# Two-layer decoder with attention, cross-attention, a state-space layer and expert feed-forwards

A Trainium2 kernel in raw Bass, and a series of changes to it. Each change is traced through the code, then its result is given.

The kernel runs a two-layer decoder on one core, with one instruction stream per engine and hand-placed semaphores between them. In the first self-attention, step `n` handles one sequence: PE forms masked scores in `bank[n % 3]`, VectorE subtracts the row maximum into `Es`, ScalarE takes the exponential, PE transposes the probabilities, ScalarE copies them to `PTs`, PE multiplies them with the values, and VectorE divides by the row sums in `normalise`. Each stage raises a counting semaphore (`a_scores`, `a_sub`, `a_exp`, `a_tr`, `a_trc`, `a_pv`, `a_norm`), and the next stage waits for its own step number. The Pool engine builds constants such as `causal` and `perm`, makes one slice of `KB` and half of `VD`, and issues the weight DMAs for later stages. The eight PSUM banks are reused throughout, so a wait must separate any two engines that use the same bank and 32-partition quadrant.

## The inputs

The reference program's inputs, by name, type and shape:

~~~text
x: float32 [16, 64, 128]
ctx_768: float32 [16, 64, 96]
mask_BxS2_bk0: bool [16, 64]
L0_attn_qkv_kernel: float32 [128, 384]
L0_attn_qkv_bias: float32 [1, 384]
L0_xattn_Wq: float32 [128, 128]
L0_xattn_bq: float32 [128]
L0_xattn_Wk: float32 [96, 128]
L0_xattn_bk: float32 [128]
L0_xattn_Wv: float32 [96, 128]
L0_xattn_bv: float32 [128]
L0_ffn_gate_w: float32 [8, 128]
L0_ffn_w1: float32 [8, 128, 128]
L0_ffn_b1: float32 [8, 128]
L0_ffn_w2: float32 [8, 128, 128]
L0_ffn_b2: float32 [8, 128]
L0_ffn_w3: float32 [8, 128, 128]
L0_ffn_b3: float32 [8, 128]
L0_ffn_sw1: float32 [128, 128]
L0_ffn_sb1: float32 [128]
L0_ffn_sw2: float32 [128, 128]
L0_ffn_sb2: float32 [128]
L0_ffn_sw3: float32 [128, 128]
L0_ffn_sb3: float32 [128]
L1_attn_A: float32 [32, 32]
L1_attn_B: float32 [32, 128]
L1_attn_C: float32 [128, 32]
L1_attn_gamma: float32 [128]
L1_attn_beta: float32 [128]
L1_xattn_W_q: float32 [128, 512]
L1_xattn_W_k: float32 [96, 512]
L1_xattn_W_v: float32 [96, 512]
L1_xattn_W_o: float32 [512, 128]
L1_xattn_b_o: float32 [128]
L1_ffn_Wg: float32 [128, 8]
L1_ffn_W1: float32 [8, 128, 256]
L1_ffn_W2: float32 [8, 256, 128]
~~~

## The kernel

This version passes the check below. Parts that the changes do not touch are left out, as marked.

~~~python
import concourse.bass as bass
from concourse import mybir
from contextlib import ExitStack
def decoder_kernel(nc: bass.Bass, w, out):
    fp32 = mybir.dt.float32
    bf16 = mybir.dt.bfloat16
    int32 = mybir.dt.int32
    uint8 = mybir.dt.uint8
    ALU = mybir.AluOpType
    ACT = mybir.ActivationFunctionType
    AX = mybir.AxisListType
    B, S, D = w["x"].shape
    DC = w["ctx_768"].shape[2]
    P = 128
    NT = B * S // P
    N = B * S
    HALF = N // 2
    EPS = 1e-5
    CH, HD = 16, 8
    GT = S // CH
    NPAIR = S // (2 * GT)
    VW = 2 * HD + 1
    VN = 2 * VW
    ATTN_SCALE = 1.0 / (2.0 * D) ** 0.5
# ... lines 25 to 27 left out
    NHP = H1 // 2
# ... lines 29 to 31 left out
    CAP = N // E1
    NS = 32
    BQ = P // NS
    ROUNDS = 6
    CLAMP = 1.0e6
    BITS, STEP = 30, 2
    NC = 2 ** STEP - 1
    HT = NT // 2
    HB = B // 2
    ctx = ExitStack()
    with ctx:
        def sb(name, shape, dt=fp32):
            return ctx.enter_context(nc.sbuf_tensor(name, shape, dt))
        def sem(name):
            return ctx.enter_context(nc.semaphore(name))
        def per_row(ap, n):
            return ap.unsqueeze(2).broadcast_to([ap.shape[0], ap.shape[1], n])
        def per_col(ap, n):
            return ap.unsqueeze(1).broadcast_to([ap.shape[0], n, ap.shape[1]])
        bank = [ctx.enter_context(nc.psum_tensor(f"bank{i}", [P, 512], fp32)) for i in range(8)]
        X = sb("X", [P, NT, D])
        XN = sb("XN", [P, NT, D])
        XT = sb("XT", [P, N])
# ... lines 55 to 57 left out
        CTX = sb("CTX", [P, NT, DC])
        CTXT = sb("CTXT", [DC, N])
# ... lines 60 to 80 left out
        BT = sb("BT", [P, NS])
        CT = sb("CT", [P, BQ, D])
# ... lines 83 to 95 left out
        KH = Wb[:, 0:N].rearrange("p (c n t) -> p n c t", c=CH, t=GT)
        VH = Wb[:, N:2 * N].rearrange("p (c n t) -> p n c t", c=CH, t=GT)
        QA = Wb[:, 2 * N:4 * N].rearrange("p (n g a) -> p n g a", g=2, a=S)
# ... lines 99 to 101 left out
        CTXTM = maskf[0:DC, :]
        QKVT = sb("QKVT", [P, 3, N])
        big = sb("big", [P, 16 * N])
        VD = big[:, 0:2 * N].rearrange("p (n r a) -> p n r a", r=2, a=S)
        KB = big[:, 8 * N:].rearrange("p (a n k) -> p a n k", a=NPAIR, k=S)
# ... lines 107 to 110 left out
        QH = V2[:, :, :].rearrange("p c s -> p (c s)").rearrange("p (c n t) -> p n c t", c=CH, t=GT)
        VB = B * NPAIR * VW
        VP = VB
# ... lines 114 to 117 left out
        OT = sb("OT", [P, N])
# ... lines 119 to 149 left out
        ST = sb("ST", [P, 2, 2, S])
        GA = QKVT[:, 2, :].rearrange("p (t d) -> p t d", d=D)
        GB = XN[:, :, :]
        nanm = QKVT[:, 1, :].bitcast(int32).rearrange("p (t d) -> p t d", d=D)
        qkv_d = [nc.dram_tensor(f"{name}_scratch", [P, N], fp32).ap() for name in ("q", "k", "v")]
        o_d = nc.dram_tensor("o_scratch", [2, P, HALF], fp32).ap()
        def pair_of(name):
            return [sem(f"{name}_a"), sem(f"{name}_b")]
# ... lines 158 to 264 left out
        r_psum = sem("r_psum")
        r_sub = sem("r_sub")
        r_exp = sem("r_exp")
        r_hit = sem("r_hit")
        r_cnt = sem("r_cnt")
        r_eq = sem("r_eq")
        r_pre = sem("r_pre")
        m_up = sem("m_up")
        m_gelu = sem("m_gelu")
        m_down = sem("m_down")
        m_ys = sem("m_ys")
        m_done = sem("m_done")
        st_out = sem("st_out")
        block = ctx.enter_context(nc.Block())
        def half(h):
            return slice(h * HALF, (h + 1) * HALF)
        def tiles(h):
            return slice(h * HT, (h + 1) * HT)
        def kv_bank(j):
            return 2 + j % 4 if j < 8 else j % 4
        SEARCH = BITS // STEP
        @block.sync
        def _(sp):
            def tokens(ap):
                return ap.rearrange("b s d -> (b s) d").rearrange("(t p) d -> p t d", p=P)
            for h in range(2):
                sp.dma_start(X[:, tiles(h), :], tokens(w["x"])[:, tiles(h), :]).then_inc(ld_x[h], 16)
            sp.dma_start(Wqkv[:, :], w["L0_attn_qkv_kernel"]).then_inc(ld_qkv, 16)
            sp.dma_start(vecs[0:3, :].rearrange("s (c e) -> s c e", e=HD),
                         w["L0_attn_qkv_bias"].rearrange("o (c s e) -> (o s) c e", s=3, e=HD)).then_inc(ld_vecs, 16)
            for row, name in ((3, "L0_xattn_bq"), (4, "L0_xattn_bk"), (13, "L0_ffn_sb1"), (22, "L0_ffn_sb3")):
                sp.dma_start(vecs[row:row + 1, :], w[name].unsqueeze(0)).then_inc(ld_vecs, 16)
            for row, name in ((5, "L0_ffn_b1"), (14, "L0_ffn_b3"), (23, "L0_ffn_gate_w")):
                sp.dma_start(vecs[row:row + 8, :], w[name]).then_inc(ld_vecs, 16)
            sp.dma_start(CTX[:, :, :], tokens(w["ctx_768"])).then_inc(ld_ctx, 16)
            sp.dma_start(Wk0[:, :], w["L0_xattn_Wk"]).then_inc(ld_x0, 16)
            sp.dma_start(Wv0[:, :], w["L0_xattn_Wv"]).then_inc(ld_x0, 16)
            sp.dma_start(Wq0[:, :], w["L0_xattn_Wq"]).then_inc(ld_x0, 16)
            def by_head(s):
                return qkv_d[s].rearrange("(c e) (h x) -> e h c x", e=HD, x=S).rearrange("e h c x -> (e h) c x")
            for s, copied, stored in ((1, k_copied, st_k), (0, q_copied, st_q), (2, v_copied, st_v)):
                sp.wait_ge(copied, 2)
                sp.dma_start(qkv_d[s], QKVT[:, s, :]).then_inc(stored, 16)
            for s, stored, dst, loaded in ((1, st_k, Wb[:, 0:N], ld_kh),
                                           (0, st_q, V2[:, :, :].rearrange("p c s -> p (c s)"), ld_qh),
                                           (2, st_v, Wb[:, N:2 * N], ld_vh)):
                sp.wait_ge(stored, 16)
                sp.dma_start(dst.rearrange("p (c x) -> p c x", x=S), by_head(s)).then_inc(loaded, 16)
            for h in range(2):
                sp.wait_ge(o_act[h], 1)
# ... lines 315 to 332 left out
        def _(pool):
# ... lines 334 to 336 left out
            nc.gpsimd.affine_select(out=ident[:, :], in_=ident[:, :], compare_op=ALU.not_equal, fill=1.0, base=0,
                                    pattern=[[-1, P]], channel_multiplier=1).then_inc(c_ident, 1)
            nc.gpsimd.memset(Apow[:, 0, 0, :], 0.0).then_inc(c_azero, 1)
            nc.gpsimd.memset(att[:, 0:VP], 0.0).then_inc(c_fill, 1)
            nc.gpsimd.memset(CT[:, :, :], 0.0).then_inc(c_fill, 1)
            nc.gpsimd.memset(causal[:, :, :], 0.0).then_inc(c_fill, 1)
            pool.wait_ge(xn_ready[1], HT)
            pool.dma_start(bv0[:, :], w["L0_xattn_bv"].partition_broadcast(P)).then_inc(ld_bv, 16)
            pool.dma_start(masku[:, :], w["mask_BxS2_bk0"].rearrange("b s -> (b s)").partition_broadcast(P)
                           ).then_inc(ld_mask, 16)
            nc.gpsimd.memset(trib[:, :], 1.0).then_inc(c_fill, 1)
            nc.gpsimd.iota(jconst[:, :, :], pattern=[[1, NC], [0, E1]], base=1, channel_multiplier=0).then_inc(c_misc, 1)
            nc.gpsimd.memset(onesb[:, :], 1.0).then_inc(c_misc, 1)
            pool.wait_ge(c_ident, 1)
            nc.gpsimd.tensor_copy(perm[:, :].rearrange("k (g c t) -> k g c t", g=2, c=CH),
                                  ident[:, :].rearrange("k (g t c) -> k g c t", g=2, c=CH)).then_inc(c_misc, 1)
            for e in range(E0):
                nc.gpsimd.memset(em8[:, :, e], float(e - E0)).then_inc(c_misc, 1)
            nc.gpsimd.memset(comb[:, :, E0], 1.0).then_inc(c_misc, 1)
            pool.wait_ge(c_fill, 4)
            for g2 in range(2):
                pool.wait_ge(c_misc, 4 + E0 + g2)
                part = causal[g2 * S:(g2 + 1) * S, :, :].rearrange("p a (c t) -> p a c t", t=GT)
                nc.gpsimd.affine_select(out=part, in_=part, compare_op=ALU.is_ge, fill=-1.0e38, base=0,
                                        pattern=[[0, NPAIR], [-1, CH], [-CH, GT]], channel_multiplier=1).then_inc(c_misc, 1)
            pool.wait_ge(c_misc, 4 + E0 + 2)
            nc.gpsimd.affine_select(out=trib[:, :], in_=trib[:, :], compare_op=ALU.is_gt, fill=0.0, base=0,
                                    pattern=[[1, P]], channel_multiplier=-1).then_inc(c_misc, 1)
            for p2 in range(2):
                pool.wait_ge(c_misc, 4 + E0 + 3 + p2)
                nc.gpsimd.memset(Vb[p2 * S:(p2 + 1) * S, :, :, p2, 2 * HD], 1.0).then_inc(c_misc, 1)
            pool.wait_ge(c_misc, 4 + E0 + 2 + 1 + 2)
            pool.wait_ge(c_heads, 1)
            pool.wait_ge(ld_kh, 16)
            nc.gpsimd.tensor_scalar(KB[:, NPAIR - 1, :, :].rearrange("p n (c t) -> p n c t", t=GT), KH,
                                    pairs[:, NPAIR - 1:NPAIR], None, ALU.mult).then_inc(kb_pool, 1)
            pool.wait_ge(kb_pool, 1)
            pool.wait_ge(ld_vh, 16)
            nc.gpsimd.tensor_copy(VD[:, :, 0, :].rearrange("p n (c t) -> p n c t", t=GT), VH).then_inc(vd_pool, 1)
            pool.wait_ge(vd_pool, 1)
            for dst, name, one in ((W1a, "L0_ffn_w1", "L0_ffn_sw1"), (W3a, "L0_ffn_w3", "L0_ffn_sw3"),
                                   (W2a, "L0_ffn_w2", "L0_ffn_sw2")):
                pool.dma_start(dst[:, 0:E0, :], w[name].rearrange("e d f -> d e f")).then_inc(ld_f0, 16)
                pool.dma_start(dst[:, E0, :], w[one]).then_inc(ld_f0, 16)
            pool.dma_start(b2a[0:E0, :], w["L0_ffn_b2"]).then_inc(ld_f0, 16)
            pool.dma_start(b2a[E0:E0 + 1, :], w["L0_ffn_sb2"].unsqueeze(0)).then_inc(ld_f0, 16)
            pool.dma_start(Wk1[:, :], w["L1_xattn_W_k"]).then_inc(ld_x1, 16)
            pool.dma_start(Wv1[:, :], w["L1_xattn_W_v"]).then_inc(ld_x1, 16)
            pool.dma_start(Wq1[:, :], w["L1_xattn_W_q"]).then_inc(ld_x1, 16)
            pool.dma_start(Wo1[:, :, :], w["L1_xattn_W_o"].rearrange("(h p) d -> p h d", p=P)).then_inc(ld_x1, 16)
            for dst, name in ((gamma, "L1_attn_gamma"), (beta, "L1_attn_beta"), (bo, "L1_xattn_b_o")):
                pool.dma_start(dst[:, :], w[name].partition_broadcast(P)).then_inc(ld_rows, 16)
            pool.dma_start(Wg[:, :], w["L1_ffn_Wg"]).then_inc(ld_rows, 16)
            for h in range(2):
                pool.wait_ge(b_added[h], 1)
                pool.wait_ge(xn_ready[h], 3 * HT)
                for e in range(E0 + 1):
                    i = (E0 + 1) * h + e
# ... lines 395 to 409 left out
        C_MISC = 4 + E0 + 2 + 1 + 2
        @block.tensor
        def _(pe):
            mm = nc.tensor.matmul
            def transpose_xn(n, h, b):
                pe.wait_ge(xn_ready[h], HT * (n + 1))
# ... lines 416 to 419 left out
                for t in range(HT):
                    last = nc.tensor.transpose(bank[b][:, t * P:(t + 1) * P], XN[:, h * HT + t, :], ident[:, :])
                last.then_inc(xt_psum[h], 1)
            pe.wait_ge(c_ident, 1)
            pe.wait_ge(ld_vecs, 128)
            nc.tensor.transpose(bank[4][:, 0:31], vecs[:, :], ident[0:31, 0:31]).then_inc(prep_psum, 1)
            pe.wait_ge(c_wp, 1)
            pe.wait_ge(prep_act, 1)
            for h in range(2):
                transpose_xn(0, h, h)
                pe.wait_ge(xt_ready[h], 1)
                for i, s in enumerate((1, 0, 2)):
                    mm(bank[2 + 3 * h + i][:, :], Wp[:, s, :], XT[:, half(h)], start=True, stop=True
                       ).then_inc(p_psum[h], 1)
            pe.wait_ge(ld_ctx, 16)
            for h in range(2):
                pe.wait_ge(xt_ready[h], 1)
                for t in range(HT):
                    last = nc.tensor.transpose(bank[h][0:DC, t * P:(t + 1) * P], CTX[:, HT * h + t, :], ident[:, :])
                last.then_inc(prep_psum, 1)
            pe.wait_ge(ld_ssm, 144)
            pe.wait_ge(k_copied, 1)
            nc.tensor.transpose(bank[2][:, 0:NS], Bn[:, :], ident[0:NS, 0:NS])
            nc.tensor.transpose(bank[2][:, NS:NS + P], Cn[:, :, :].rearrange("p q n -> p (q n)"), ident[:, :])
            nc.tensor.transpose(bank[2][:, NS + P:NS + 2 * P], Apow[:, 0, 0, :], ident[:, :]).then_inc(prep_psum, 1)
            pe.wait_ge(ld_x0, 48)
            pe.wait_ge(prep_act, 3)
            for h in range(2):
                mm(bank[h][:, :], Wk0[:, :], CTXT[:, half(h)], start=True, stop=True).then_inc(prep_psum, 1)
            pe.wait_ge(q_copied, 2)
            pe.wait_ge(v_copied, 2)
            for h in range(2):
                for t in range(HT):
                    last = mm(bank[6 + h][:, t * P:(t + 1) * P], CTXT[:, (HT * h + t) * P:(HT * h + t + 1) * P],
                              Wv0[:, :], start=True, stop=True)
                last.then_inc(v0_psum, 1)
            def transpose_values(g):
                if g == 0:
                    pe.wait_ge(vd_pool, 1)
                    pe.wait_ge(vd_act, 1)
                if g == 2:
                    pe.wait_ge(v0_ready, 2)
                for i in range(4):
                    last = nc.tensor.transpose(bank[4 + g][:, i * P:(i + 1) * P],
                                               VD[:, 4 * g + i, :, :].rearrange("p r a -> p (r a)"), ident[:, :])
                last.then_inc(v2_psum, 1)
            def scores(n):
                if n == 0:
                    pe.wait_ge(c_misc, C_MISC)
                    pe.wait_ge(prep_act, 5)
                    pe.wait_ge(pow_ready, 1)
                if n >= 3:
                    pe.wait_ge(a_sub, n - 2)
                dst = bank[n % 3]
                mm(dst[:, :], perm[:, :], causal[:, :, :].rearrange("p a k -> p (a k)"), start=True, stop=False)
                if n == 0:
                    pe.wait_ge(kb_dve, 4)
                    pe.wait_ge(kb_act, 3)
                    pe.wait_ge(kb_pool, 1)
                    pe.wait_ge(qa_dve, 2)
                mm(dst[:, :], QA[:, n, :, :].rearrange("p g a -> p (g a)"), KB[:, :, n, :], start=False, stop=True).then_inc(a_scores, 1)
            def transpose_probs(n):
                pe.wait_ge(a_exp, n + 1)
                if n >= 1:
                    pe.wait_ge(a_trc, n)
                for p4 in range(4):
                    last = nc.tensor.transpose(bank[3][:, p4 * P:(p4 + 1) * P],
                                               Es[:, n % 3, p4 * P:(p4 + 1) * P], ident[:, :])
                last.then_inc(a_tr, 1)
            def weigh_values(n):
                pe.wait_ge(a_trc, n + 1)
                if n == 0:
                    pe.wait_ge(vb_act, 4)
                    pe.wait_ge(vb_dve, 4)
                if n >= 2:
                    pe.wait_ge(a_norm, n - 1)
                for p4 in range(4):
                    first = (4 * n + p4) * 2 * VW
                    last = mm(bank[4 + n % 2][:, p4 * VN:(p4 + 1) * VN],
                              PTs[:, n % 2, p4 * P:(p4 + 1) * P], att[:, first:first + VN], start=True, stop=True)
                last.then_inc(a_pv, 1)
            def outputs_by_feature(h):
                pe.wait_ge(a_norm, HB * (h + 1))
                if h == 0:
                    pe.wait_ge(pow_ready, ROUNDS)
                for pair in range(NPAIR):
                    last = nc.tensor.transpose(bank[(6, 0)[h] + pair // 4][0:S, (pair % 4) * P:(pair % 4 + 1) * P],
                                               Opos[:, h, pair, :, :].rearrange("p e b -> p (e b)"), ident[:, :])
                    if pair % 4 == 3:
                        last.then_inc(o_psum[h], 1)
            def power(r):
                pe.wait_ge(pow_ready, r)
                if r == 1:
                    pe.wait_ge(vb_dve, 4)
                mm(bank[7][:, 0:P], Apow[:, r - 1, 1, :], Apow[:, r - 1, 0, :], start=True, stop=True)
                mm(bank[7][:, P:2 * P], Apow[:, r - 1, 0, :], Apow[:, r - 1, 1, :], start=True, stop=True
                   ).then_inc(pow_psum, 1)
            def outputs_by_token(h):
# ... lines 518 to 522 left out
                for t in range(HT):
                    last = nc.tensor.transpose(bank[6][:, t * P:(t + 1) * P],
                                               OT[:, (h * HT + t) * P:(h * HT + t + 1) * P], ident[:, :])
                last.then_inc(x_psum[h], 1)
            def cross0_q(h):
                pe.wait_ge(xt_ready[h], 2)
                mm(bank[6][:, :], Wq0[:, :], XT[:, half(h)], start=True, stop=True).then_inc(b_q[h], 1)
            def cross0_scores(h):
                pe.wait_ge(b_qc[h], 1)
                pe.wait_ge(prep_act, 5)
                for i in range(HB):
                    u, o, r, b = i // 4, (i // 2) % 2, i % 2, h * HB + i
                    last = mm(bank[6][o * S:(o + 1) * S, (2 * u + r) * S:(2 * u + r + 1) * S],
                              Q0T[:, b * S:(b + 1) * S], K0T[:, b * S:(b + 1) * S], start=True, stop=True)
                last.then_inc(b_scores[h], 1)
            def cross0_transpose(h):
                pe.wait_ge(b_prob[h], 1)
                for u in range(2):
                    last = nc.tensor.transpose(bank[6][:, u * P:(u + 1) * P],
                                               E0s[:, h * HALF + u * P:h * HALF + (u + 1) * P], ident[:, :])
                last.then_inc(b_tr[h], 1)
# ... lines 544 to 559 left out
            def gate_transpose(h):
                pe.wait_ge(g_comb[h], 1)
                for t in range(HT):
                    last = nc.tensor.transpose(bank[7][0:E0 + 1, t * P:(t + 1) * P], comb[:, h * HT + t, :],
                                               ident[:, :])
                last.then_inc(g_combt[h], 1)
            def up0_first(h, e):
# ... lines 567 to 574 left out
                if i >= 2:
                    pe.wait_ge(f_silu, i - 1)
                mm(bank[i % 2][:, :], W1a[:, e, :], XT[:, half(h)], start=True, stop=True).then_inc(f_h1, 1)
            def up0_third(h, e):
                i = (E0 + 1) * h + e
                if i >= 2:
                    pe.wait_ge(f_h, i - 1)
                mm(bank[2 + i % 2][:, :], W3a[:, e, :], XT[:, half(h)], start=True, stop=True).then_inc(f_h3, 1)
            def up0(h, e):
                up0_first(h, e)
                up0_third(h, e)
# ... lines 586 to 622 left out
            def widen(h, r):
                k = 2 ** r
                pe.wait_ge(s_state[h], r + 1)
                dst = bank[7][:, 0:2 * S].rearrange("p (b s) -> p b s", s=S)[:, :, k:S]
                mm(dst, Apow[:, r, 1, :], ST[:, h, :, 0:S - k], start=False, stop=(r == ROUNDS - 1),
                   skip_group_check=True).then_inc(s_psum[h], 1)
            def read_out(h):
                pe.wait_ge(s_state[h], ROUNDS + 1)
                if h == 1:
                    pe.wait_ge(s_gelu[0], 1)
                mm(bank[6][:, :], ST[:, h, :, :].rearrange("p b s -> p (b s)"),
                   CT[:, :, :].rearrange("p q d -> p (q d)"), start=True, stop=True).then_inc(s_y[h], 1)
            def queries1(h, i):
                if i == 0:
# ... lines 637 to 718 left out
            def count(i):
                pe.wait_ge(r_hit, i + 1)
                mm(bank[6][:, 0:NC * E1 * NT], onesb[:, :], hit[:, :, :].rearrange("p a t -> p (a t)"),
                   start=True, stop=True).then_inc(r_cnt, 1)
            def count_next(rounds):
                i = next(rounds, None)
                if i is not None:
                    count(i)
                if i == SEARCH:
                    prefix()
# ... lines 729 to 863 left out
        def _(act):
            AF = nc.scalar.activation
            def copy_xt(n, h, b):
                act.wait_ge(xt_psum[h], n + 1)
                AF(XT[:, half(h)], bank[b][:, :], ACT.Copy).then_inc(xt_ready[h], 1)
            act.wait_ge(c_azero, 1)
            for q in range(BQ):
# ... lines 871 to 875 left out
            AF(Wp[:, :, :].rearrange("d s (c e) -> d c s e", e=HD),
               Wqkv[:, :].rearrange("d (c s e) -> d c s e", s=3, e=HD), ACT.Copy).then_inc(c_wp, 1)
            act.wait_ge(prep_psum, 1)
            AF(cols[:, :], bank[4][:, 0:31], ACT.Copy).then_inc(prep_act, 1)
            copy_xt(0, 0, 0)
            act.wait_ge(prep_act, 1)
            def by_head(bank_i):
                return bank[bank_i][:, :].rearrange("p (n h t) -> p n h t", h=CH, t=GT)
            def head_rows(s, h):
                return QKVT[:, s, :].rearrange("p (h n t) -> p n h t", h=CH, t=GT)[:, h * HB:(h + 1) * HB, :, :]
            act.wait_ge(p_psum[0], 1)
            AF(head_rows(1, 0), by_head(2), ACT.Identity, bias=cols[:, 1:2]).then_inc(k_copied, 1)
# ... lines 888 to 894 left out
            for h in range(2):
                act.wait_ge(prep_psum, 2 + h)
                AF(CTXT[:, half(h)], bank[h][0:DC, :], ACT.Copy).then_inc(prep_act, 1)
            act.wait_ge(prep_psum, 4)
            act.wait_ge(c_fill, 4)
            AF(BT[:, :], bank[2][:, 0:NS], ACT.Copy)
            for q in range(BQ):
                rows = slice(q * NS, (q + 1) * NS)
                AF(CT[rows, q, :], bank[2][rows, NS:NS + P], ACT.Copy)
            AF(Apow[:, 0, 1, :], bank[2][:, NS + P:NS + 2 * P], ACT.Copy).then_inc(pow_ready, 1)
            for h in range(2):
                act.wait_ge(prep_psum, 5 + h)
# ... lines 907 to 909 left out
            for a in range(4, 7):
                AF(KB[:, a, :, :].rearrange("p n (c t) -> p n c t", t=GT), KH, ACT.Copy, scale=pairs[:, a:a + 1]
                   ).then_inc(kb_act, 1)
            act.wait_ge(ld_vh, 16)
            AF(VD[:, :, 1, :].rearrange("p n (c t) -> p n c t", t=GT), VH, ACT.Copy).then_inc(vd_act, 1)
            def value_blocks(g):
                act.wait_ge(v2_psum, g + 1)
                act.wait_ge(c_misc, C_MISC)
                for r in range(2):
                    rows = slice(r * S, (r + 1) * S)
                    for g2 in range(2):
                        last = AF(Vb[rows, 4 * g:4 * g + 4, :, r, g2 * HD:(g2 + 1) * HD],
                                  bank[4 + g][rows, :].rearrange("p (n e q r g) -> p n q r g e", n=4, e=HD, r=2, g=2
                                                                 )[:, :, :, r, g2, :], ACT.Copy)
                    last.then_inc(vb_act, 1)
            def power(r):
                act.wait_ge(pow_psum, r)
                AF(Apow[:, r, :, :], bank[7][:, 0:2 * P].rearrange("p (a n) -> p a n", a=2), ACT.Copy
                   ).then_inc(pow_ready, 1)
            def exponentials(n):
                act.wait_ge(a_sub, n + 1)
                AF(Es[:, n % 3, :], Es[:, n % 3, :], ACT.Exp, scale=ATTN_SCALE).then_inc(a_exp, 1)
            def copy_probs(n):
                act.wait_ge(a_tr, n + 1)
                if n >= 2:
                    act.wait_ge(a_pv, n - 1)
                AF(PTs[:, n % 2, :], bank[3][:, :], ACT.Copy).then_inc(a_trc, 1)
            def outputs_by_feature(h):
                act.wait_ge(o_psum[h], 1)
                if h == 1:
                    act.wait_ge(st_o[0], 16)
                AF(OT2[:, :, 0:S // 2].rearrange("p c (q g t) -> p q g c t", q=4, g=2)[:, :, 0, :, :],
                   bank[(6, 0)[h]][0:S, :].rearrange("p (q g c t) -> p q g c t", q=4, g=2, c=CH)[:, :, 0, :, :], ACT.Copy)
                AF(OT2[:, :, 0:S // 2].rearrange("p c (q g t) -> p q g c t", q=4, g=2)[:, :, 1, :, :],
                   bank[(6, 0)[h]][0:S, :].rearrange("p (q g c t) -> p q g c t", q=4, g=2, c=CH)[:, :, 1, :, :], ACT.Copy
                   ).then_inc(o_act[h], 1)
            def cross0_q(h):
                act.wait_ge(b_q[h], 1)
                AF(Q0T[:, half(h)], bank[6][:, :], ACT.Identity, bias=cols[:, 3:4]).then_inc(b_qc[h], 1)
            def cross0_exp(h):
                act.wait_ge(b_sub[h], 1)
                e = E0s[:, h * HALF:h * HALF + 2 * P]
                AF(e, e, ACT.Exp, scale=XATTN0_SCALE).then_inc(b_exp[h], 1)
            def cross0_copy(h):
                act.wait_ge(b_tr[h], 1)
                AF(E0s[:, h * HALF + 2 * P:(h + 1) * HALF], bank[6][:, 0:2 * P], ACT.Copy).then_inc(b_trc[h], 1)
            def gate_exp(h):
                act.wait_ge(g_sub[h], 1)
                AF(rt[:, 1, tiles(h), :], rt[:, 1, tiles(h), :], ACT.Exp).then_inc(g_exp[h], 1)
            def gate_copy(h):
                act.wait_ge(g_combt[h], 1)
                AF(combT[:, half(h)], bank[7][0:E0 + 1, :], ACT.Copy).then_inc(g_combc[h], 1)
            def silu(h, e):
                i = (E0 + 1) * h + e
                act.wait_ge(f_h1, i + 1)
                if i >= 1:
                    act.wait_ge(f_h, i)
                AF(sil0[:, :], bank[i % 2][:, :], ACT.Silu, bias=cols[:, 5 + e:6 + e]).then_inc(f_silu, 1)
            def weigh0(h, e):
# ... lines 969 to 973 left out
                for t in range(HT):
                    tt = HT * h + t
                    last = AF(part0[:, i % 2, t, :], bank[4 + i % 2][:, t * P:(t + 1) * P], ACT.Copy,
                              scale=comb[:, tt, e:e + 1])
                last.then_inc(f_part, 1)
            def keys_values1(j):
                h, i = j // 8, (j % 8) // 2
                act.wait_ge(kv_psum, j + 1)
                dst = K1T[:, i, half(h)] if j % 2 == 0 else V1[:, HT * h + i, :]
                AF(dst, bank[kv_bank(j)][:, :], ACT.Copy).then_inc(kv_ready, 1)
            def gelu_states(h):
                act.wait_ge(s_y[h], 1)
                AF(GA[:, tiles(h), :], bank[6][:, :].rearrange("p (t d) -> p t d", d=D), ACT.Gelu
                   ).then_inc(s_gelu[h], 1)
            def queries1(h, i):
                act.wait_ge(c_q[h], i + 1)
                AF(Q1T[:, i, half(h)], bank[4 + 2 * h + i % 2][:, :], ACT.Copy).then_inc(c_qc[h], 1)
            def exponentials1(t):
                act.wait_ge(c_sub, t + 1)
                AF(Es[:, t % 3, :], Es[:, t % 3, :], ACT.Exp, scale=XATTN1_SCALE).then_inc(c_exp, 1)
            def copy_probs1(t):
                act.wait_ge(c_tr, t + 1)
                if t >= 2:
                    act.wait_ge(c_pv, t - 1)
                AF(PTs[:, t % 2, :], bank[2][:, :], ACT.Copy).then_inc(c_trc, 1)
            def copy_values1(t):
                act.wait_ge(c_pv, t + 1)
                if t >= 2:
                    act.wait_ge(c_wo, t - 1)
                for b2 in range(2):
                    AF(OTs[:, t % 2, :, b2 * S:(b2 + 1) * S],
                       bank[3 + b2][:, 0:NHP * S].rearrange("p (h n) -> p h n", n=S), ACT.Copy).then_inc(c_otc, 1)
            def gelu(e, f, h):
                i = 4 * e + 2 * h + f
                act.wait_ge(m_up, i + 1)
                if e >= 2:
                    act.wait_ge(m_down, 2 * (e - 2) + h + 1)
                AF(hid[:, e % 2, f, half(h)], bank[i % 4][:, :], ACT.Gelu).then_inc(m_gelu, 1)
            def copy_ys(e, h):
                act.wait_ge(m_down, 2 * e + h + 1)
                AF(ys[:, e, tiles(h), :], bank[4 + h][:, :].rearrange("p (t d) -> p t d", d=D), ACT.Copy
                   ).then_inc(m_ys, 1)
# ... lines 1016 to 1107 left out
        def _(dve):
            V = nc.vector
            steps = [0]
            def then(ins):
                steps[0] += 1
                ins.then_inc(v_step, 1)
                dve.wait_ge(v_step, steps[0])
# ... lines 1115 to 1121 left out
            def root_guess(h):
                r, var, bits = rs[:, 0, tiles(h)], rs[:, 1, tiles(h)], rs[:, 4, tiles(h)]
                then(V.tensor_scalar(var, mv[:, tiles(h), 1], EPS, None, ALU.add))
                then(V.tensor_scalar(bits.bitcast(int32), var.bitcast(int32), 1, None, ALU.logical_shift_right))
                then(V.tensor_tensor(r.bitcast(int32), magic[:, :], bits.bitcast(int32), ALU.subtract))
# ... lines 1127 to 1133 left out
            def root_second(h):
                r, var, y2, p = (rs[:, i, tiles(h)] for i in range(4))
                then(V.tensor_tensor(y2, r, r, ALU.mult))
                then(V.scalar_tensor_tensor(p, y2, -0.5, var, ALU.mult, ALU.mult))
                then(V.scalar_tensor_tensor(r, p, 1.5, r, ALU.add, ALU.mult))
            def root(h):
                root_guess(h)
                root_third(h)
                root_second(h)
            def ln_moments(n, h):
                if n == 3:
                    dve.wait_ge(f_acc, (E0 + 1) * (h + 1))
                moments(X, h)
            def ln_apply(n, h):
                if n >= 1:
                    dve.wait_ge(xt_ready[h], n)
                for t in range(h * HT, (h + 1) * HT):
                    V.tensor_scalar(XN[:, t, :], X[:, t, :], mv[:, t, 0:1], rs[:, 0, t:t + 1], ALU.subtract, ALU.mult
                                    ).then_inc(xn_ready[h], 1)
            def layernorm(n, h):
                ln_moments(n, h)
                root(h)
                ln_apply(n, h)
            def less_max(logits, cut, sub_done):
                then(V.tensor_reduce(rv[:, 0, cut], logits, AX.X, ALU.max))
                V.tensor_tensor(rt[:, 1, cut, :], logits, per_row(rv[:, 0, cut], E0), ALU.subtract).then_inc(sub_done, 1)
            def over_sum(cut, exp_done):
                dve.wait_ge(exp_done, 1)
                then(V.tensor_reduce(rv[:, 1, cut], rt[:, 1, cut, :], AX.X, ALU.add))
                then(V.reciprocal(rv[:, 2, cut], rv[:, 1, cut]))
                then(V.tensor_tensor(rt[:, 0, cut, :], rt[:, 1, cut, :], per_row(rv[:, 2, cut], E0), ALU.mult))
            def first_max(src, one_hot, cut):
                then(V.tensor_reduce(rv[:, 3, cut], src, AX.X, ALU.max))
                then(V.tensor_tensor(rt[:, 2, cut, :], src, per_row(rv[:, 3, cut], E0), ALU.is_equal))
                then(V.tensor_tensor(rt[:, 2, cut, :], rt[:, 2, cut, :], em8[:, cut, :], ALU.mult))
                then(V.tensor_reduce(rv[:, 4, cut], rt[:, 2, cut, :], AX.X, ALU.min))
                then(V.tensor_tensor(one_hot, em8[:, cut, :], per_row(rv[:, 4, cut], E0), ALU.is_equal))
# ... lines 1171 to 1178 left out
            for h in range(2):
                dve.wait_ge(prep_act, 1)
                dve.wait_ge(p_psum[h], 2)
                V.tensor_scalar(QKVT[:, 0, :].rearrange("p (h n t) -> p n h t", h=CH, t=GT)[:, h * HB:(h + 1) * HB, :, :],
                                bank[3 + 3 * h][:, :].rearrange("p (n h t) -> p n h t", h=CH, t=GT),
                                cols[:, 0:1], None, ALU.add).then_inc(q_copied, 1)
            def mask_context():
# ... lines 1186 to 1201 left out
            for a in range(4):
                V.tensor_scalar(KB[:, a, :, :].rearrange("p n (c t) -> p n c t", t=GT), KH, pairs[:, a:a + 1], None,
                                ALU.mult).then_inc(kb_dve, 1)
            dve.wait_ge(ld_qh, 16)
            for g2 in range(2):
                V.tensor_scalar(QA[:, :, g2, :].rearrange("p n (c t) -> p n c t", t=GT), QH, evens[:, g2:g2 + 1], None,
                                ALU.mult).then_inc(qa_dve, 1)
            def value_blocks(g):
                dve.wait_ge(v2_psum, g + 1)
                dve.wait_ge(c_misc, C_MISC)
                for r in range(2):
                    rows = slice(r * S, (r + 1) * S)
                    for g2 in range(2):
                        last = V.tensor_copy(Vb[rows, 4 * g:4 * g + 4, :, r, g2 * HD:(g2 + 1) * HD],
                                             bank[4 + g][rows, :].rearrange("p (n e q r g) -> p n q r g e", n=4, e=HD, r=2,
                                                                            g=2)[:, :, :, r, g2, :])
                    last.then_inc(vb_dve, 1)
            def normalise(n):
                dve.wait_ge(a_pv, n + 1)
                o = bank[4 + n % 2][:, 0:4 * VN].rearrange("p (q v) -> p q v", q=4)[:, :, 0:2 * VW]
                o = o.rearrange("p q (r v) -> p q r v", r=2)
                then(V.reciprocal(rO[:, n, :].rearrange("p (q r) -> p q r", r=2), o[:, :, :, 2 * HD]))
                inv = rO[:, n, :].rearrange("p (q r) -> p q r", r=2)
                for g2 in range(2):
                    rows = slice(g2 * S, (g2 + 1) * S)
                    last = V.tensor_tensor(
                        Opos[rows, n // HB, :, :, n % HB].rearrange("p (q r) e -> p q r e", r=2),
                        o[rows, :, :, g2 * HD:(g2 + 1) * HD],
                        inv[rows, :, :].unsqueeze(3).broadcast_to([S, 4, 2, HD]), ALU.mult)
                last.then_inc(a_norm, 1)
            def subtract_max(n):
                dve.wait_ge(a_scores, n + 1)
                s = bank[n % 3][:, :].rearrange("p (a s) -> p a s", s=S)
                then(V.tensor_reduce(mx0[:, n, :], s, AX.X, ALU.max))
                if n >= 3:
                    dve.wait_ge(a_tr, n - 2)
                V.tensor_tensor(Es[:, n % 3, :].rearrange("p (a s) -> p a s", s=S), s, per_row(mx0[:, n, :], S),
                                ALU.subtract).then_inc(a_sub, 1)
            def outputs_by_feature(h):
                dve.wait_ge(o_psum[h], 2)
                if h == 1:
                    dve.wait_ge(st_o[0], 16)
                for g2 in range(2):
                    last = V.tensor_copy(
                        OT2[:, :, S // 2:S].rearrange("p c (q g t) -> p q g c t", q=4, g=2)[:, :, g2, :, :],
                        bank[(7, 1)[h]][0:S, :].rearrange("p (q g c t) -> p q g c t", q=4, g=2, c=CH)[:, :, g2, :, :])
                last.then_inc(o_dve[h], 1)
            def add_attention(h):
                dve.wait_ge(x_psum[h], 1)
                then(V.tensor_tensor(X[:, tiles(h), :], bank[6][:, :].rearrange("p (t d) -> p t d", d=D),
                                     X[:, tiles(h), :], ALU.add))
            def cross0_sub(h):
                dve.wait_ge(b_scores[h], 1)
                s = bank[6][:, 0:2 * P].rearrange("p (a s) -> p a s", s=S)
                e = E0s[:, h * HALF:h * HALF + 2 * P].rearrange("p (a s) -> p a s", s=S)
                then(V.tensor_reduce(sm[:, NT + h, 0, 0:4], s, AX.X, ALU.max))
                V.tensor_tensor(e, s, per_row(sm[:, NT + h, 0, 0:4], S), ALU.subtract).then_inc(b_sub[h], 1)
            def cross0_prob(h):
                dve.wait_ge(b_exp[h], 1)
                e = E0s[:, h * HALF:h * HALF + 2 * P].rearrange("p (a s) -> p a s", s=S)
                then(V.tensor_reduce(sm[:, NT + h, 1, 0:4], e, AX.X, ALU.add))
                then(V.reciprocal(sm[:, NT + h, 2, 0:4], sm[:, NT + h, 1, 0:4]))
                V.tensor_tensor(e, e, per_row(sm[:, NT + h, 2, 0:4], S), ALU.mult).then_inc(b_prob[h], 1)
            def cross0_add(h):
                dve.wait_ge(b_pv[h], 1)
                V.tensor_tensor(X[:, tiles(h), :], bank[6][:, :].rearrange("p (t d) -> p t d", d=D),
                                X[:, tiles(h), :], ALU.add).then_inc(b_added[h], 1)
                dve.wait_ge(b_added[h], 1)
            def gate_sub(h):
                dve.wait_ge(g_psum[h], 1)
                less_max(bank[7][:, 0:HT * E0].rearrange("p (t e) -> p t e", e=E0), tiles(h), g_sub[h])
            def gate_first(h):
                cut = tiles(h)
                over_sum(cut, g_exp[h])
                first_max(rt[:, 0, cut, :], rt[:, 3, cut, :], cut)
# ... lines 1277 to 1291 left out
            def state(h, r):
                dve.wait_ge(s_psum[h], r + 1)
                V.tensor_copy(ST[:, h, :, :], bank[7][:, 0:2 * S].rearrange("p (b s) -> p b s", s=S)
                              ).then_inc(s_state[h], 1)
            def states_moments(h):
                dve.wait_ge(s_gelu[h], 1)
                moments(GA, h)
            def states_apply(h):
                for t in range(h * HT, (h + 1) * HT):
                    last = V.tensor_scalar(GB[:, t, :], GA[:, t, :], mv[:, t, 0:1], rs[:, 0, t:t + 1], ALU.subtract,
                                           ALU.mult)
                then(last)
            def norm_states(h):
                states_moments(h)
                root(h)
                states_apply(h)
            def affine_states(h):
                cut = tiles(h)
                dve.wait_ge(ld_rows, 64)
                then(V.tensor_tensor(GB[:, cut, :], GB[:, cut, :], per_col(gamma[:, :], HT), ALU.mult))
                then(V.tensor_tensor(GB[:, cut, :], GB[:, cut, :], per_col(beta[:, :], HT), ALU.add))
# ... lines 1313 to 1335 left out
            def probs1(t):
                dve.wait_ge(c_exp, t + 1)
                e = Es[:, t % 3, :].rearrange("p (a s) -> p a s", s=S)
                then(V.tensor_reduce(sm[:, t, 1, :], e, AX.X, ALU.add))
                V.reciprocal(sm[:, t, 2, :], sm[:, t, 1, :]).then_inc(c_sum, 1)
            def add1(t):
                dve.wait_ge(bo_added, t // HT + 1)
                dve.wait_ge(c_wo, t + 1)
                V.tensor_tensor(X[:, t, :], bank[5][:, 0:D], X[:, t, :], ALU.add).then_inc(c_added, 1)
                if t % HT == HT - 1:
                    dve.wait_ge(c_added, t + 1)
            def search_bits():
                dve.wait_ge(c_misc, C_MISC)
                for i in range(SEARCH):
                    last = V.tensor_scalar(jshift[:, i, :], jconst[:, :, :].rearrange("p j e -> p (j e)"),
                                           BITS - STEP * (i + 1), None, ALU.logical_shift_left)
                then(last)
# ... lines 1353 to 1547 left out
_NAMES = ["x", "ctx_768", "mask_BxS2_bk0", "L0_attn_qkv_kernel", "L0_attn_qkv_bias", "L0_xattn_Wq", "L0_xattn_bq",
# ... lines 1549 to 1553 left out
def kernel(**inputs):
# ... lines 1555 to 1560 left out
    for name in _NAMES:
        a = np.ascontiguousarray(inputs[name])
        arrays[f"in_{name}"] = a
        w[name] = nc.dram_tensor(f"in_{name}", a.shape, _mybir.dt.from_np(a.dtype), kind="ExternalInput").ap()
    out = nc.dram_tensor("out", arrays["in_x"].shape, _mybir.dt.float32, kind="ExternalOutput").ap()
# ... lines 1566 to 1569 left out
~~~

## The check

Each version is built for the chip and then run in the instruction-level simulator with its race detector on. The run must end, and the outputs must be finite and agree with the reference within bounds. A version can fail by a data race (a PSUM bank conflict among them), a semaphore race, a deadlock, NaN or inf, wrong values, a read of memory that it has not written, or a refusal by the build. The simulator fills memory that was never written with NaN and refuses most reads of bytes that still belong to an earlier tile.

## Change 1, to the kernel above

~~~diff
--- before.py
+++ after.py
@@ -280,6 +280,8 @@
             return slice(h * HALF, (h + 1) * HALF)
         def tiles(h):
             return slice(h * HT, (h + 1) * HT)
+        def pv(n):
+            return bank[5][:, n % 3 * 4 * VN:(n % 3 + 1) * 4 * VN]
         def kv_bank(j):
             return 2 + j % 4 if j < 8 else j % 4
         SEARCH = BITS // STEP
@@ -480,10 +482,12 @@
                 mm(dst[:, :], QA[:, n, :, :].rearrange("p g a -> p (g a)"), KB[:, :, n, :], start=False, stop=True).then_inc(a_scores, 1)
             def transpose_probs(n):
                 pe.wait_ge(a_exp, n + 1)
-                if n >= 1:
-                    pe.wait_ge(a_trc, n)
+                if n == 1:
+                    pe.wait_ge(vb_act, 2)
+                if n >= 2:
+                    pe.wait_ge(a_trc, n - 1)
                 for p4 in range(4):
-                    last = nc.tensor.transpose(bank[3][:, p4 * P:(p4 + 1) * P],
+                    last = nc.tensor.transpose(bank[3 + n % 2][:, p4 * P:(p4 + 1) * P],
                                                Es[:, n % 3, p4 * P:(p4 + 1) * P], ident[:, :])
                 last.then_inc(a_tr, 1)
             def weigh_values(n):
@@ -491,11 +495,11 @@
                 if n == 0:
                     pe.wait_ge(vb_act, 4)
                     pe.wait_ge(vb_dve, 4)
-                if n >= 2:
-                    pe.wait_ge(a_norm, n - 1)
+                if n >= 3:
+                    pe.wait_ge(a_norm, n - 2)
                 for p4 in range(4):
                     first = (4 * n + p4) * 2 * VW
-                    last = mm(bank[4 + n % 2][:, p4 * VN:(p4 + 1) * VN],
+                    last = mm(pv(n)[:, p4 * VN:(p4 + 1) * VN],
                               PTs[:, n % 2, p4 * P:(p4 + 1) * P], att[:, first:first + VN], start=True, stop=True)
                 last.then_inc(a_pv, 1)
             def outputs_by_feature(h):
@@ -933,7 +937,7 @@
                 act.wait_ge(a_tr, n + 1)
                 if n >= 2:
                     act.wait_ge(a_pv, n - 1)
-                AF(PTs[:, n % 2, :], bank[3][:, :], ACT.Copy).then_inc(a_trc, 1)
+                AF(PTs[:, n % 2, :], bank[3 + n % 2][:, :], ACT.Copy).then_inc(a_trc, 1)
             def outputs_by_feature(h):
                 act.wait_ge(o_psum[h], 1)
                 if h == 1:
@@ -1218,7 +1222,7 @@
                     last.then_inc(vb_dve, 1)
             def normalise(n):
                 dve.wait_ge(a_pv, n + 1)
-                o = bank[4 + n % 2][:, 0:4 * VN].rearrange("p (q v) -> p q v", q=4)[:, :, 0:2 * VW]
+                o = pv(n).rearrange("p (q v) -> p q v", q=4)[:, :, 0:2 * VW]
                 o = o.rearrange("p q (r v) -> p q r v", r=2)
                 then(V.reciprocal(rO[:, n, :].rearrange("p (q r) -> p q r", r=2), o[:, :, :, 2 * HD]))
                 inv = rO[:, n, :].rearrange("p (q r) -> p q r", r=2)
~~~

The change packs the attention outputs of three successive steps into column ranges of `bank[5]` through `pv(n)`, and alternates the probability transposes between `bank[3]` and `bank[4]`, with the waits rewritten. Two things are to be checked: whether `weigh_values` never writes `bank[5]` while `normalise` of an earlier step reads it, and whether `vb_act` at 2 means `bank[4]` has been fully read.

`pv(n)` starts at column `n % 3 * 4 * VN`. With `VN` at 34 each range has 136 columns, so three successive steps share no byte of `bank[5]`. They do share the bank. The Trainium skill, page "PSUM — Partial Sum Buffer", states that a TensorE write and a VectorE read of one bank and quadrant collide even at disjoint columns. `weigh_values` asks for `a_norm` only from `n` = 3 on, and then for `n - 2`, which counts up to `normalise(n - 3)`.

Take `n` = 1. `weigh_values(1)` starts at `a_trc` 2, and the waits behind that count go back over `a_tr`, `a_exp` and `a_sub`; none names `a_norm`. `normalise(0)` starts at `a_pv` 1. Its reciprocal reads within columns 0 to 135 while `weigh_values(1)` writes 136 to 271, on all partitions, with no wait between them.

As for `vb_act`, `value_blocks` raises it once per `r`, after both `g2` reads, so 2 is one complete call. It carries no order for `bank[5]`, where VectorE and PE collide.

Verdict: it fails with a data race.

Result: the version failed with a data race.

~~~text
PsumBankConflict: PSUM bank conflict (core 0): DVE READ(bank5) and the earlier PE WRITE(bank5) both use PSUM bank 5, partitions 0-31, and nothing orders them: the earlier instruction is PE instruction #82 and engine DVE is only synchronized with PE instructions through #72. Two engines may not access one 2048-byte PSUM bank within the same 32-partition quadrant at the same time, reads included and whether or not their bytes overlap (here partitions 0-127 on PE and 0-127 on DVE): the bank is one single-ported RAM per partition and the hardware does not arbitrate. On trn2 the NEFF runs to completion and NRT reports TRAINIUM_NC_ERROR_TYPE_PSUM_COLLISION (NRT_EXEC_COMPLETED_WITH_ERR, code 1004), a colliding read can return corrupted data and a colliding Activation or DVE write is mostly dropped; measured for every pairing of a PE write, an Activation read or write and a DVE read or write in one block, clean across quadrants and across banks. Order the two with a semaphore wait, or put them on different banks. (neuron-cc's scheduler fences such pairs, in a pass concourse does not run; Tile serializes the accesses to each PSUM bank.)
[cut]
~~~

## Change 2, to the kernel above

~~~diff
--- before.py
+++ after.py
@@ -370,10 +370,8 @@
             pool.wait_ge(ld_kh, 16)
             nc.gpsimd.tensor_scalar(KB[:, NPAIR - 1, :, :].rearrange("p n (c t) -> p n c t", t=GT), KH,
                                     pairs[:, NPAIR - 1:NPAIR], None, ALU.mult).then_inc(kb_pool, 1)
-            pool.wait_ge(kb_pool, 1)
             pool.wait_ge(ld_vh, 16)
             nc.gpsimd.tensor_copy(VD[:, :, 0, :].rearrange("p n (c t) -> p n c t", t=GT), VH).then_inc(vd_pool, 1)
-            pool.wait_ge(vd_pool, 1)
             for dst, name, one in ((W1a, "L0_ffn_w1", "L0_ffn_sw1"), (W3a, "L0_ffn_w3", "L0_ffn_sw3"),
                                    (W2a, "L0_ffn_w2", "L0_ffn_sw2")):
                 pool.dma_start(dst[:, 0:E0, :], w[name].rearrange("e d f -> d e f")).then_inc(ld_f0, 16)
~~~

The change removes the two waits in which the Pool engine waits for its own `kb_pool` and `vd_pool` increments. Two things are to be checked: whether the copy into `VD` touches no bytes that the preceding multiply into `KB` writes, and whether the weight DMAs issued next write only bytes that the Pool instructions possibly still in flight neither read nor write.

The multiply writes `KB[:, NPAIR - 1, :, :]`. `KB` begins at column `8 * N` of `big`, so this slice is columns 15N to 16N. The copy writes the `r` = 0 blocks of `VD`, inside columns 0 to 2N. Their inputs are `Wb[:, 0:N]` with `pairs`, and `Wb[:, N:2 * N]`; `Wb` is in use before `big` is allocated, so it is no view of `big`. Neither instruction touches a byte that the other writes. Both cover 128 partitions from 0, so each Q7 core has the same sixteen partitions in both and takes its shares in queue order.

For the DMAs, look at who else uses these bytes. PE reads `VD` only after `vd_pool` and `KB` only after `kb_pool`; ScalarE reads `VH`; ScalarE and VectorE read `KH` and `pairs`. In the kernel above, no wait on those reads stands between `pool.wait_ge(vd_pool, 1)` and the DMAs. A destination inside `KB`, `VD`, `KH` or `VH` would therefore race there already, and that kernel passes; `pairs` is a tensor of its own. The destinations lie elsewhere, and both increments still reach PE.

Verdict: it passes the check.

Result: the version passed the check.

## Change 3, on top of change 2

~~~diff
--- before.py
+++ after.py
@@ -356,9 +356,9 @@
             pool.wait_ge(c_fill, 4)
             for g2 in range(2):
                 pool.wait_ge(c_misc, 4 + E0 + g2)
-                part = causal[g2 * S:(g2 + 1) * S, :, :].rearrange("p a (c t) -> p a c t", t=GT)
+                part = causal[g2 * S:(g2 + 1) * S, :, :]
                 nc.gpsimd.affine_select(out=part, in_=part, compare_op=ALU.is_ge, fill=-1.0e38, base=0,
-                                        pattern=[[0, NPAIR], [-1, CH], [-CH, GT]], channel_multiplier=1).then_inc(c_misc, 1)
+                                        pattern=[[0, NPAIR], [-1, S]], channel_multiplier=1).then_inc(c_misc, 1)
             pool.wait_ge(c_misc, 4 + E0 + 2)
             nc.gpsimd.affine_select(out=trib[:, :], in_=trib[:, :], compare_op=ALU.is_gt, fill=0.0, base=0,
                                     pattern=[[1, P]], channel_multiplier=-1).then_inc(c_misc, 1)
~~~

The change builds `causal` with a two-dimensional `affine_select` pattern over plain key positions, in place of the pattern split into `c` and `t`. Two things are to be checked: whether the key order of `causal`, as the mask matmul in `scores` reads it, equals the key order of `KB`, and whether the new pattern covers every element of `part`.

`KB` is filled through `"p n (c t) -> p n c t"` from `KH`, so its key index is `c * GT + t`, with `GT` = 4 and `CH` = 16. The row side shows which position that is: `perm` takes its `(g c t)` columns from `ident` in `(g t c)` order, so index `c * 4 + t` stands for position `t * 16 + c`. The old pattern, `[-1, CH], [-CH, GT]`, compared the query with `c + 16 * t` at that same index. The new pattern compares it with the index itself. `scores` still reads `causal` flat, `"p a k -> p (a k)"`, and adds it to products with `KB[:, :, n, :]`.

Take the query at position 1. The mask now opens indices 0 and 1. In `KB` these are positions 0 and 16, so a future key is admitted. Position 1 sits at index 4 and stays masked.

The new pattern covers `NPAIR * S` = 512 elements, the whole of `part`, on 64 partitions. Every element is written, but most with the mask of another key, so the attention weights are wrong.

Verdict: it gives wrong values.

Result: the version gave wrong values.

~~~text
output 0 (16, 64, 128): relative error 3.901e-01 (under 2e-2 is asked for); farthest at (2, 48, 63): -7.329320907592773 for 7.062453269958496
~~~

## Change 4, to the kernel above

This one passes the check and is taken as given; later changes start from it.

~~~diff
--- before.py
+++ after.py
@@ -356,9 +356,9 @@
             pool.wait_ge(c_fill, 4)
             for g2 in range(2):
                 pool.wait_ge(c_misc, 4 + E0 + g2)
-                part = causal[g2 * S:(g2 + 1) * S, :, :].rearrange("p a (c t) -> p a c t", t=GT)
+                part = causal[g2 * S:(g2 + 1) * S, :, :]
                 nc.gpsimd.affine_select(out=part, in_=part, compare_op=ALU.is_ge, fill=-1.0e38, base=0,
-                                        pattern=[[0, NPAIR], [-1, CH], [-CH, GT]], channel_multiplier=1).then_inc(c_misc, 1)
+                                        pattern=[[0, NPAIR], [-1, S]], channel_multiplier=1).then_inc(c_misc, 1)
             pool.wait_ge(c_misc, 4 + E0 + 2)
             nc.gpsimd.affine_select(out=trib[:, :], in_=trib[:, :], compare_op=ALU.is_gt, fill=0.0, base=0,
                                     pattern=[[1, P]], channel_multiplier=-1).then_inc(c_misc, 1)
@@ -471,7 +471,8 @@
                 if n >= 3:
                     pe.wait_ge(a_sub, n - 2)
                 dst = bank[n % 3]
-                mm(dst[:, :], perm[:, :], causal[:, :, :].rearrange("p a k -> p (a k)"), start=True, stop=False)
+                mm(dst[:, :], perm[:, :], causal[:, :, :].rearrange("p a (t c) -> p a c t", c=CH), start=True,
+                   stop=False)
                 if n == 0:
                     pe.wait_ge(kb_dve, 4)
                     pe.wait_ge(kb_act, 3)
@@ -480,10 +481,12 @@
                 mm(dst[:, :], QA[:, n, :, :].rearrange("p g a -> p (g a)"), KB[:, :, n, :], start=False, stop=True).then_inc(a_scores, 1)
             def transpose_probs(n):
                 pe.wait_ge(a_exp, n + 1)
-                if n >= 1:
-                    pe.wait_ge(a_trc, n)
+                if n == 1:
+                    pe.wait_ge(vb_act, 2)
+                if n >= 2:
+                    pe.wait_ge(a_trc, n - 1)
                 for p4 in range(4):
-                    last = nc.tensor.transpose(bank[3][:, p4 * P:(p4 + 1) * P],
+                    last = nc.tensor.transpose(bank[3 + n % 2][:, p4 * P:(p4 + 1) * P],
                                                Es[:, n % 3, p4 * P:(p4 + 1) * P], ident[:, :])
                 last.then_inc(a_tr, 1)
             def weigh_values(n):
@@ -491,11 +494,11 @@
                 if n == 0:
                     pe.wait_ge(vb_act, 4)
                     pe.wait_ge(vb_dve, 4)
-                if n >= 2:
-                    pe.wait_ge(a_norm, n - 1)
+                if n >= 1:
+                    pe.wait_ge(a_norm, n)
                 for p4 in range(4):
                     first = (4 * n + p4) * 2 * VW
-                    last = mm(bank[4 + n % 2][:, p4 * VN:(p4 + 1) * VN],
+                    last = mm(bank[5][:, p4 * VN:(p4 + 1) * VN],
                               PTs[:, n % 2, p4 * P:(p4 + 1) * P], att[:, first:first + VN], start=True, stop=True)
                 last.then_inc(a_pv, 1)
             def outputs_by_feature(h):
@@ -933,7 +936,7 @@
                 act.wait_ge(a_tr, n + 1)
                 if n >= 2:
                     act.wait_ge(a_pv, n - 1)
-                AF(PTs[:, n % 2, :], bank[3][:, :], ACT.Copy).then_inc(a_trc, 1)
+                AF(PTs[:, n % 2, :], bank[3 + n % 2][:, :], ACT.Copy).then_inc(a_trc, 1)
             def outputs_by_feature(h):
                 act.wait_ge(o_psum[h], 1)
                 if h == 1:
@@ -1218,7 +1221,7 @@
                     last.then_inc(vb_dve, 1)
             def normalise(n):
                 dve.wait_ge(a_pv, n + 1)
-                o = bank[4 + n % 2][:, 0:4 * VN].rearrange("p (q v) -> p q v", q=4)[:, :, 0:2 * VW]
+                o = bank[5][:, 0:4 * VN].rearrange("p (q v) -> p q v", q=4)[:, :, 0:2 * VW]
                 o = o.rearrange("p q (r v) -> p q r v", r=2)
                 then(V.reciprocal(rO[:, n, :].rearrange("p (q r) -> p q r", r=2), o[:, :, :, 2 * HD]))
                 inv = rO[:, n, :].rearrange("p (q r) -> p q r", r=2)
~~~

## Change 5, on top of change 4

~~~diff
--- before.py
+++ after.py
@@ -370,10 +370,8 @@
             pool.wait_ge(ld_kh, 16)
             nc.gpsimd.tensor_scalar(KB[:, NPAIR - 1, :, :].rearrange("p n (c t) -> p n c t", t=GT), KH,
                                     pairs[:, NPAIR - 1:NPAIR], None, ALU.mult).then_inc(kb_pool, 1)
-            pool.wait_ge(kb_pool, 1)
             pool.wait_ge(ld_vh, 16)
             nc.gpsimd.tensor_copy(VD[:, :, 0, :].rearrange("p n (c t) -> p n c t", t=GT), VH).then_inc(vd_pool, 1)
-            pool.wait_ge(vd_pool, 1)
             for dst, name, one in ((W1a, "L0_ffn_w1", "L0_ffn_sw1"), (W3a, "L0_ffn_w3", "L0_ffn_sw3"),
                                    (W2a, "L0_ffn_w2", "L0_ffn_sw2")):
                 pool.dma_start(dst[:, 0:E0, :], w[name].rearrange("e d f -> d e f")).then_inc(ld_f0, 16)
~~~

The change takes out the Pool engine's waits on its own `kb_pool` and `vd_pool`, leaving both increments in place. Two things are to be checked: whether the DMAs into `W1a`, `W3a` and `W2a` avoid all bytes that the unfinished Pool instructions use, and whether the `KB` multiply and the `VD` copy have no bytes in common that either one writes.

After the `VD` copy the Pool queue goes straight to the DMAs into `W1a`, `W3a` and `W2a`. The two Pool instructions use `KB[:, NPAIR - 1, :, :]`, `VD[:, :, 0, :]`, `KH`, `VH` and `pairs`. Other engines read all of these but the multiply's column of `pairs`, a tensor of its own: PE reads `KB` in `scores` after `kb_pool` and `VD` in `transpose_values` after `vd_pool`, ScalarE reads `VH` for `vd_act`, and both ScalarE and VectorE read `KH`. In the version it starts from, the DMAs follow `pool.wait_ge(vd_pool, 1)` with no wait for any of those reads. A destination in the bytes they read would have raced in that version, which passes. The DMAs write other bytes.

In `big` the multiply fills columns 15N to 16N, and the copy stays inside 0 to 2N. They read the first and second N columns of `Wb`, which is named before `big` is allocated and so is separate. Neither reads what the other writes.

Both start at partition 0 and span 128, so one core has the same sixteen partitions in each and works through its queue in order. The increments still release `scores(0)` and `transpose_values(0)`.

Verdict: it passes the check.

Result: the version passed the check.
